# A change to a kernel

A Trainium2 kernel in raw Bass. Each change is traced through the code before it is run; then its result is given, and at the end why.

## The inputs

The reference program's inputs, by name, type and shape:

~~~text
x: float32 [32, 128, 256]
ctx_1024: float32 [32, 128, 256]
mask_BxS2_ik0: int32 [32, 128]
g_xattn: float32 [2]
g_ffn: float32 [2]
L0_ffn_W: float32 [256, 256]
L0_ffn_Wp: float32 [64, 256]
L0_ffn_bp: float32 [64]
L0_ffn_sim: float32 [64, 4]
L0_ffn_temp: float32 [1]
L0_ffn_Wd0: float32 [1, 256]
L0_ffn_Wu0: float32 [256, 1]
L0_ffn_Wd1: float32 [2, 256]
L0_ffn_Wu1: float32 [256, 2]
L0_ffn_Wd2: float32 [4, 256]
L0_ffn_Wu2: float32 [256, 4]
L0_ffn_Wd3: float32 [8, 256]
L0_ffn_Wu3: float32 [256, 8]
L1_xattn_Wq: float32 [256, 256]
L1_xattn_Wk: float32 [256, 256]
L1_xattn_Wv: float32 [256, 256]
L1_xattn_Wo: float32 [256, 256]
L1_ffn_router_w: float32 [256, 8]
L1_ffn_w_in: float32 [8, 256, 256]
L1_ffn_b_in: float32 [8, 256]
L1_ffn_w_out: float32 [8, 256, 256]
L1_ffn_b_out: float32 [8, 256]
~~~

## The kernel

This version passes the check below. Parts that the changes do not touch are left out, as marked.

~~~python
# ... lines 1 to 3 stand in the diff
F32 = mybir.dt.float32
F16 = mybir.dt.float16
U32 = mybir.dt.uint32
I32 = mybir.dt.int32
ALU = mybir.AluOpType
ACT = mybir.ActivationFunctionType
AX = mybir.AxisListType.X
BATCH, S, D = 32, 128, 256
KT = D // 128
NP = BATCH // 2
HEADS, HD = 16, 16
PROJ = 64
# ... lines 16 to 19 left out
NE = 8
PROBS = 2
TOP = 2
TOKENS = BATCH * S
BLK = 256
SUB = BLK // 128
CAP = TOKENS + BLK
TILES = (TOP * TOKENS + NE * (BLK - 1)) // BLK
BLOCKS = SUB * TILES
SPARES = TILES - TOP * TOKENS // BLK
LEFT = BLOCKS * 128
XB, YB, CHUNK = 5, 5, 8
# ... lines 32 to 37 left out
K_CAP, K_ID = 0, NE
K_TRI = K_ID + NE
# ... lines 40 to 45 stand in the diff
J_ORDER = (("k", 1), ("q", 2), ("v", 1))
G_ORDER = (("logits", 5), ("down", 2), ("rank", 5), ("small", 1))
def live(p):
    return range(p, p + 1) if 0 <= p < NP else ()
def prior(order, t, name):
    names = [k for k, _ in order]
    at = t * len(order) + names.index(name) - 1
# ... lines 53 to 62 left out
def build(nc, x, ctx, mask, gates_in, temp, bp, sim, wall, wp, wu, wo, w_in, b_in, w_out, b_out, decay, eye, before,
          routing, y_rows_in, left_rows_in, out):
    st = ExitStack()
    with st:
        def sb(name, shape, dt=F32):
            return st.enter_context(nc.sbuf_tensor(name, shape, dt))
        def bank(name, dt=F32):
            return st.enter_context(nc.psum_tensor(name, [128, 512], dt))
        def sem(name):
            return st.enter_context(nc.semaphore(name))
# ... lines 73 to 78 left out
        wu_f32 = sb("wu_f32", [128, D])
        wu_parts = sb("wu_parts", [128, D], F16)
        small_bias = sb("small_bias", [128, SMALL])
        gates_raw = sb("gates_raw", [128, 4])
        tanh_g = sb("tanh_g", [128, 4])
# ... lines 84 to 93 left out
        temp_t = sb("temp_t", [PROJ, 1])
# ... lines 95 to 98 left out
        xs = sb("xs", [128, BATCH, D])
        route = sb("route", [128, KCOLS])
        before_t = sb("before_t", [128, 128], F16)
        ones16 = sb("ones16", [128, 128], F16)
        gate_all = sb("gate_all", [128, BATCH, TOP])
        rdiff = sb("rdiff", [128, BATCH, NE])
        picks = sb("picks", [128, BATCH * TOP, NE])
# ... lines 106 to 127 stand in the diff
        owner = sb("owner", [128, PLANNED - EARLY])
        table = sb("table", [1, len(LINES), PLANNED], I32)
        bout_t = sb("bout_t", [128, NE, D])
        def two(name, shape, dt=F32):
# ... lines 132 to 138 left out
        outer, front, pairs = sb, ExitStack(), ExitStack()
        def sb(name, shape, dt=F32):
            return pairs.enter_context(nc.sbuf_tensor(name, shape, dt))
        def two(name, shape, dt=F32):
            return [sb(f"{name}{i}", shape, dt) for i in range(2)]
        def right(name, shape, dt=F32):
            return front.enter_context(nc.sbuf_tensor(name, shape, dt, side="right"))
        def right_two(name, shape, dt=F32):
# ... lines 147 to 159 left out
        q_blank = two("q_stack", [128, HEADS * 128])
# ... lines 161 to 168 left out
        rank = two("rank", [128, 3, NE])
# ... lines 170 to 211 left out
        def several(name, n, shape, dt=F32):
# ... lines 213 to 224 left out
        rrec = outer("rrec", [128, BATCH, NE])
        rexp = outer("rexp", [128, BATCH, NE])
        rsum = outer("rsum", [128, BATCH])
        rinv = outer("rinv", [128, BATCH])
# ... lines 229 to 235 stand in the diff
        bank_r = P["R"][:, :].rearrange("p (b d) -> p b d", b=2)
# ... lines 237 to 246 left out
        bank_o = P["O"][:, :].rearrange("p (b d) -> p b d", b=2)
# ... lines 248 to 255 stand in the diff
        s_small_bias = sem("projection_bias_loaded")
        s_const = sem("constants_loaded")
        s_wkv = sem("key_value_weights_loaded")
        s_wrest = sem("small_query_weights_loaded")
# ... lines 260 to 266 stand in the diff
        s_set_p = sem("setup_pool_steps")
        s_set_t = sem("setup_products")
        s_set_a = sem("setup_scalar_steps")
# ... lines 270 to 276 stand in the diff
        s_stats = {k: sem(f"stats_{k}_made") for k in LN}
# ... lines 278 to 320 left out
        s_r = sem("rank_steps")
# ... lines 322 to 327 left out
        s_ew_lo = sem("expert_weights_lo_made")
# ... lines 329 to 334 stand in the diff
        s_xb_t = sem("block_transposed")
# ... lines 336 to 343 left out
        s_y_out = sem("expert_output_made")
# ... lines 345 to 350 stand in the diff
        N_IOTA = 2 * NA + 1 + 4
        scratch = [nc.dram_tensor(f"parts_scratch{i}", (len(KINDS), 128, KT * 256), F16, kind="Internal").ap()
                   for i in range(2)]
        store_x = nc.dram_tensor("store_x", (NE * CAP + SPARES * BLK, WIDE), F32, kind="Internal").ap()
        store_y = nc.dram_tensor("store_y", (AGAIN + LEFT, D), F32, kind="Internal").ap()
# ... lines 356 to 360 left out
        def plan_reader(eng, line, top):
            row_at, known = LINES.index(line), {}
            def load(c):
                regs = [eng.alloc_register(f"{line}_{c + k}") for k in range(CHUNK)]
# ... lines 365 to 371 stand in the diff
            def entry(i, ahead=2):
                for j in (i, i + ahead):
                    if j < PLANNED and j not in known and (j < EARLY or i >= EARLY):
# ... lines 375 to 378 left out
        def _(sp):
# ... lines 380 to 422 left out
            row_at = plan_reader(sp, "row", NE * CAP + (SPARES - 1) * BLK)
            def load_block(i):
# ... lines 425 to 430 left out
                if i == EARLY:
                    for x in range(2):
                        sp.wait_ge(s_scat[x], 16 * 2 * TOP * NP // 2)
                    sp.wait_ge(s_spare, 16 * SPARES)
                if i >= XB:
                    sp.wait_ge(s_xb_t, i - XB + 1)
# ... lines 437 to 442 stand in the diff
                    .then_inc(s_pad, 16)
            def zero_spare(i):
                at = NE * CAP + BLK * i
# ... lines 446 to 497 left out
            load_block(4)
# ... lines 499 to 518 stand in the diff
        def _(pool):
            pool.memset(minus_half[:, :], -0.5).then_inc(s_set_p, 1)
            at = 0
            for a, r in enumerate(RANKS):
                pool.memset(adapter_id[:, :, at:at + r], float(NA - a)).then_inc(s_iota, 1)
# ... lines 524 to 546 left out
            def scatter(p, at):
# ... lines 548 to 550 left out
                if p == 0:
# ... lines 552 to 557 stand in the diff
                pool.indirect_dma_start(store_y, bass.IndirectOffsetOnAxis(y_row[n][:, b:b + 1], 0),
                                        y_out[n][:, b, :], None).then_inc(s_y_kept[n], 16)
            def setup():
                pool.wait_ge(s_set, 3)
                pool.tensor_tensor(sim_inv[:, :], sim_sq[:, :], minus_half[0:PROJ, 0:NA], ALU.pow).then_inc(s_set_p, 1)
# ... lines 563 to 599 left out
# ... lines 600 to 617 stand in the diff
                act.wait_ge(loaded, 16)
                act.activation(w_hi[:, :, c:c + n], w_f32[:, :, c:c + n], ACT.Copy).then_inc(s_whi, 1)
            def hi(k, p, dst):
                act.wait_ge(s_t[k], p + 1)
                act.activation(dst.rearrange("p k (b s) -> p k b s", b=2), bank_t, ACT.Copy).then_inc(s_hi[k], 1)
            def normed(k, p, src, dst):
                q = p % 2
                act.wait_ge(s_shift[k], p + 1)
                for b in range(2):
                    act.activation(dst(b), src(b), ACT.Identity, bias=shift[k][q][:, b:b + 1],
                                   scale=rstd[k][q][:, b:b + 1]).then_inc(s_xn[k], 1)
            def gained(p):
# ... lines 630 to 632 left out
                for b in range(2):
                    act.activation(x1[q][:, b, :], x_in[q][:, b, :], ACT.Identity, bias=shift["A"][q][:, b:b + 1],
                                   scale=ln_gain[q][:, b:b + 1]).then_inc(s_xn["A"], 1)
# ... lines 636 to 692 left out
            def copy_av(p):
                act.wait_ge(s_pv, 4 * (p + 1))
                need(act, s_o, p)
                act.activation(av[:, :, :, :], bank_av, ACT.Copy).then_inc(s_av, 1)
            def gate_ratios():
# ... lines 698 to 703 stand in the diff
                if i >= 2:
                    act.wait_ge(s_h, i - 1)
                act.activation(xb_hi[q][:, :, :], xb_banks[side(i)], ACT.Copy).then_inc(s_xb_hi, 1)
            biases = bin_t[:, :, :].rearrange("p e m -> p (e m)")
            bias_at = plan_reader(act, "bias_at", KT * (NE - 1))
            def gelu(i):
                q, at = i % 2, bias_at(i)
# ... lines 711 to 728 left out
            def small_weights_hi():
                act.wait_ge(s_set, 7)
                weights_hi(s_wrest, C_SMALL, WCOLS - C_SMALL)
# ... lines 732 to 738 stand in the diff
# ... lines 739 to 820 left out
            for i in range(5, TILES + 1):
                if i < TILES:
# ... lines 823 to 828 stand in the diff
                terms = [(l, r) for l, r in zip(lhs, rhs)]
# ... lines 830 to 940 left out
            def transpose_down(t, p):
# ... lines 942 to 948 stand in the diff
# ... lines 949 to 1173 left out
        def _(dve):
            dve.memset(wu_f32[:, :], 0.0).then_inc(s_zero, 1)
            dve.memset(ones[:, :], 1.0).then_inc(s_zero, 1)
# ... lines 1177 to 1186 stand in the diff
            def weights_lo(n, c, w):
                dve.wait_ge(s_whi, n)
                dve.tensor_tensor(w_lo[:, :, c:c + w], w_f32[:, :, c:c + w], w_hi[:, :, c:c + w], ALU.subtract)\
# ... lines 1190 to 1201 left out
            def shifts(k, p):
                q = p % 2
                dve.wait_ge(s_rstd[k], p + 1)
                dve.scalar_tensor_tensor(out=shift[k][q][:, :], in0=mv[k][q][:, :, 0], scalar=-1.0,
                                         in1=rstd[k][q][:, :], op0=ALU.mult, op1=ALU.mult).then_inc(s_shift[k], 1)
            def statistics_a(p):
                dve.wait_ge(s_x[p % 2], 16 * (p // 2 + 1))
                statistics("A", p, lambda b: x_in[p % 2][:, b, :])
# ... lines 1210 to 1216 stand in the diff
            def shifts_a(p):
# ... lines 1218 to 1352 left out
            def rank_rows(p):
                dve.wait_ge(s_rank, p + 1)
                need(dve, s_r, RANK_STEPS * (p - 1) + 1)
                so_far = rank[(p - 1) % 2][:, 2:3, :] if p else route[:, K_CAP:K_CAP + NE].unsqueeze(1)
                dve.tensor_tensor(rank[p % 2][:, :, :], g_rank, so_far.broadcast_to([128, 3, NE]), ALU.add)\
# ... lines 1358 to 1363 stand in the diff
            def slots(p):
                dve.wait_ge(s_r, RANK_STEPS * p + 2)
                need(dve, s_scat[p % 2], 16 * 2 * TOP * (p // 2))
                with nc.allow_low_precision(reason="row numbers are whole"):
                    dve.tensor_reduce(slot_u[p % 2][:, :].rearrange("p (b k) -> p b k", b=2), pick_row[:, :, :, :], AX,
# ... lines 1369 to 1514 stand in the diff
                    ins.then_inc(s_gate, 1)
                def after(n):
                    dve.wait_ge(s_gate, n)
# ... lines 1518 to 1542 left out
            def copy_lo(i):
# ... lines 1544 to 1547 left out
                dve.tensor_tensor(xb_lo[q][:, :, :], xb_banks[side(i)], xb_hi[q][:, :, :], ALU.subtract)                    .then_inc(s_xb_lo, 1)
            def take_rows(i):
                n = i % YB
                dve.wait_ge(s_xb[i % XB], 16 * (i // XB + 1))
# ... lines 1552 to 1558 stand in the diff
# ... lines 1559 to 1564 left out
            out_bias_at = plan_reader(dve, "out_bias_at", D * (NE - 1))
            def add_bias(i):
                n, at = i % YB, out_bias_at(i)
                if i == 0:
                    dve.wait_ge(s_eb, 32)
                if i >= YB:
                    dve.wait_ge(s_y_kept[n], 16 * SUB * (i // YB))
# ... lines 1572 to 1577 stand in the diff
                dve.tensor_tensor((win_lo, wout_lo)[n % 2][:, n // 2, :, :], w_stage[n % 2][:, :, :],
                                  (win_hi, wout_hi)[n % 2][:, n // 2, :, :], ALU.subtract).then_inc(s_ew_lo, 1)
            def similarities():
                dve.wait_ge(s_set_t, 1)
                dve.tensor_scalar(sim_sq[:, :], P["O"][0:PROJ, 0:NA], 1e-24, None, ALU.max).then_inc(s_set, 1)
# ... lines 1583 to 1589 stand in the diff
# ... lines 1590 to 1594 left out
                dve.tensor_copy(small_bias[:, PROJ + RSUM:SMALL], P["O"][:, 16:16 + NA]).then_inc(s_set, 1)
                dve.wait_ge(s_small_bias, 16)
# ... lines 1597 to 1603 stand in the diff
# ... lines 1604 to 1887 left out
            for i in range(7, TILES + 2):
# ... lines 1889 to 1891 left out
                if i - 1 < TILES:
                    hidden_lo(i - 1)
# ... lines 1894 to 1922 stand in the diff
    from concourse.bass_utils import run_bass_kernel_spmd as run
# ... lines 1924 to 1952 left out
    for name, v in arrays.items():
        v = np.ascontiguousarray(v)
        feed[f"in_{name}"] = v
        aps.append(nc.dram_tensor(f"in_{name}", v.shape, mybir.dt.from_np(v.dtype), kind="ExternalInput").ap())
# ... lines 1957 to 1960 left out
~~~

## The check

Each version is built for the chip and then run in the instruction-level simulator with its race detector on. The run must end, and the outputs must be finite and agree with the reference within bounds. A version can fail by a data race, a semaphore race, a deadlock, NaN or inf, wrong values, a read of memory that it has not written, or a refusal by the build. The simulator fills memory that was never written with NaN and refuses most reads of bytes that still belong to an earlier tile.

## Change 1, to the kernel above

~~~diff
--- before.py
+++ after.py
@@ -1,3 +1,4 @@
+import math
 from contextlib import ExitStack
 import concourse.bass as bass
 from concourse import mybir
@@ -40,6 +41,7 @@
 K_THR = K_TRI + NE * NE
 K_BLK = K_THR + NE * (TOKENS // 128)
 EARLY, EARLY_PAIRS = 16, 12
+STAGES = (8, EARLY_PAIRS, 14, NP)
 PLANNED = EARLY + -(-(TILES - EARLY) // CHUNK) * CHUNK
 KCOLS = K_BLK + PLANNED
 T_ORDER = (("T", 1), ("C", 2), ("B", 1), ("E", 4))
@@ -106,22 +108,21 @@
         y_rows = sb("y_rows", [128, NP, 2 * TOP])
         left_rows = sb("left_rows", [128, BLOCKS])
         zeros = sb("zeros", [128, WIDE])
-        count = sb("count", [128, NE])
-        n_blocks = sb("n_blocks", [128, NE])
-        over = sb("over", [128, NE, TOKENS // BLK])
-        ends = sb("ends", [128, NE, NE])
-        end = sb("end", [128, NE])
-        capped = sb("capped", [128, NE + 1])
-        used = sb("used", [128, NE + 1])
-        used_on = sb("used_on", [128, NE])
-        remain = sb("remain", [128, NE])
-        skip = sb("skip", [128, NE])
+        seen = sb("seen", [128, len(STAGES), NE])
+        cuts = sb("cuts", [128, len(STAGES) + 1, NE])
+        added = sb("added", [128, len(STAGES), NE])
+        ahead = sb("ahead", [128, len(STAGES)])
+        end = sb("end", [128, len(STAGES), NE])
+        starts = sb("starts", [128, len(STAGES) * NE + 1])
+        skip = sb("skip", [128, len(STAGES) * NE])
+        capped = sb("capped", [128, 2 * NE + 1])
+        used = sb("used", [128, 2, NE])
+        caps = sb("caps", [128, NE])
         last_end = sb("last_end", [128, NE + 1])
         last_on = sb("last_on", [128, NE])
-        passed = sb("passed", [128, PLANNED - EARLY, NE])
-        skipped = sb("skipped", [128, PLANNED - EARLY, NE])
-        lasts = sb("lasts", [128, PLANNED - EARLY, NE])
+        early_room = sb("early_room", [128, 2 * NE * (2 * 128 * EARLY_PAIRS // BLK + NE) + EARLY * 3 * NE])
         row_sum = sb("row_sum", [128, PLANNED - EARLY])
+        row_at = sb("row_at", [128, PLANNED - EARLY])
         last_sum = sb("last_sum", [128, PLANNED - EARLY])
         again = sb("again", [128, PLANNED - EARLY])
         is_again = sb("is_again", [128, TILES - EARLY, SUB])
@@ -229,7 +230,6 @@
         pick_exp = outer("pick_exp", [128, BATCH, TOP, NE])
         top_exp = outer("top_exp", [128, BATCH, TOP])
         y_got = [outer(f"y_got{i}", [128, 2, TOP * D]) for i in range(PICK_BUFS)]
-        half_sum = [outer(f"half_sum{i}", [128, D]) for i in range(2)]
         result = [outer(f"result{i}", [128, 2, D]) for i in range(PICK_BUFS)]
         names = ["R", "T", "J", "F", "G", "S0", "S1", "O"]
         P = {n: bank(f"ps_{n}") for n in names}
@@ -248,8 +248,7 @@
         xb_banks = [P[n][:, :].rearrange("p (k s) -> p k s", k=KT) for n in ("R", "T")]
         hid_banks = [P[n][:, :].rearrange("p (k s) -> p k s", k=KT) for n in ("F", "S0")]
         y_banks = [P[n][:, :].rearrange("p (b d) -> p b d", b=SUB) for n in ("J", "S1")]
-        s_gates = sem("gates_loaded")
-        s_temp = sem("temperature_loaded")
+        s_gates = sem("gates_and_temperature_loaded")
         s_sim = sem("similarities_loaded")
         s_decay = sem("decay_loaded")
         s_ident = sem("identity_loaded")
@@ -260,7 +259,6 @@
         s_wbase = sem("base_weights_loaded")
         s_wo = sem("output_weights_loaded")
         s_wup = sem("adapter_ups_loaded")
-        s_tanh = sem("gates_tanh_made")
         s_zero = sem("zeroed")
         s_iota = sem("iotas_made")
         s_set = sem("setup_vector_steps")
@@ -270,7 +268,6 @@
         s_keep = sem("mask_compared")
         s_whi = sem("weights_hi_made")
         s_wlo = sem("weights_lo_made")
-        s_up_hi = sem("adapter_ups_hi_made")
         s_up_lo = sem("adapter_ups_lo_made")
         s_x = [sem(f"x_loaded{i}") for i in range(2)]
         s_c = [sem(f"ctx_loaded{i}") for i in range(2)]
@@ -329,6 +326,7 @@
         s_rsig = sem("router_sigmoids_made")
         s_gate = sem("gate_steps")
         s_plan = sem("plan_steps")
+        s_seen = sem("counts_kept")
         s_pad = sem("padding_zeroed")
         s_spare = sem("spare_rows_zeroed")
         s_xb = [sem(f"block_loaded{i}") for i in range(XB)]
@@ -345,6 +343,8 @@
         s_y_kept = [sem(f"expert_output_scattered{i}") for i in range(YB)]
         s_got = [sem(f"outputs_loaded{i}") for i in range(PICK_BUFS)]
         s_half = sem("first_choice_added")
+        s_scaled = sem("second_choice_scaled")
+        s_sum = sem("choices_summed")
         s_fin = sem("output_made")
         s_out = [sem(f"output_stored{i}") for i in range(PICK_BUFS)]
         N_CONST = 5
@@ -365,7 +365,7 @@
                 if c == 0:
                     eng.wait_ge(s_plan, EARLY_STEPS)
                 if c == EARLY:
-                    eng.wait_ge(s_plan, EARLY_STEPS + 2 + PLAN_STEPS)
+                    eng.wait_ge(s_plan, EARLY_STEPS + 1 + PLAN_STEPS)
                 eng.reg_load(regs, table[0:1, row_at, c:c + CHUNK])
                 for k, x in enumerate(regs):
                     known[c + k] = bass.RuntimeValue.of_register_unchecked(x).with_bounds(min_val=0, max_val=top)
@@ -437,6 +437,23 @@
                     sp.wait_ge(s_y_row, i - XB + 1)
                 sp.dma_start(xb[n][:, :, :], store_x[bass.ds(row_at(i, 0), BLK), :]
                              .rearrange("(b p) c -> p b c", b=SUB)).then_inc(s_xb[n], 16)
+            def load_outputs(n):
+                k = n % PICK_BUFS
+                if n == 0 or tiles_of(n) > tiles_of(n - 1):
+                    for i in range(YB):
+                        sp.wait_ge(s_y_kept[i], 16 * SUB * len(range(i, tiles_of(n), YB)))
+                at = LEFT + 2 * n * TOP * 128
+                sp.dma_start(y_got[k][:, :, :], store_y[at:at + 2 * TOP * 128]
+                             .rearrange("(b s k) d -> s b (k d)", b=2, k=TOP)).then_inc(s_got[k], 16)
+            def store_pair(n):
+                k = n % PICK_BUFS
+                if n < 0:
+                    return
+                if n < STREAMED:
+                    sp.wait_ge(s_sum, 2 * n + 2)
+                else:
+                    sp.wait_ge(s_fin, 2 * (n - STREAMED) + 2)
+                sp.dma_start(out[2 * n:2 * n + 2].rearrange("b s d -> s b d"), result[k][:, :, :]).then_inc(s_out[k], 16)
             zero_rows = zeros[:, :].unsqueeze(1).broadcast_to([128, SUB, WIDE])
             def zero_first(e):
                 sp.dma_start(store_x[CAP * e:CAP * e + BLK, :].rearrange("(b p) c -> p b c", b=SUB), zero_rows)\
@@ -499,20 +516,14 @@
             stack_queries(15)
             for i in range(5, TILES):
                 load_block(i)
-            for i in range(YB):
-                sp.wait_ge(s_y_kept[i], 16 * SUB * len(range(i, TILES, YB)))
-            for n in range(NP + PICK_BUFS - 1):
-                if n < NP:
-                    if n >= PICK_BUFS:
-                        sp.wait_ge(s_fin, 2 * (n - PICK_BUFS + 1))
-                    at = LEFT + 2 * n * TOP * 128
-                    sp.dma_start(y_got[n % PICK_BUFS][:, :, :], store_y[at:at + 2 * TOP * 128]
-                                 .rearrange("(b s k) d -> s b (k d)", b=2, k=TOP)).then_inc(s_got[n % PICK_BUFS], 16)
-                m = n - (PICK_BUFS - 1)
-                if m >= 0:
-                    sp.wait_ge(s_fin, 2 * m + 2)
-                    sp.dma_start(out[2 * m:2 * m + 2].rearrange("b s d -> s b d"), result[m % PICK_BUFS][:, :, :])\
-                        .then_inc(s_out[m % PICK_BUFS], 16)
+                if i >= OUT_AT:
+                    store_pair(i - OUT_AT - PICK_BUFS)
+                    load_outputs(i - OUT_AT)
+            for n in range(TILES - OUT_AT, NP):
+                store_pair(n - PICK_BUFS)
+                load_outputs(n)
+            for n in range(NP - PICK_BUFS, NP):
+                store_pair(n)
             for i in range(PICK_BUFS):
                 sp.wait_ge(s_out[i], 16 * NP // PICK_BUFS)
         @block.gpsimd
@@ -552,6 +563,13 @@
                     pool.wait_ge(s_pad, 16 * NE)
                 pool.indirect_dma_start(store_x, bass.IndirectOffsetOnAxis(slot_u[q][:, at:at + 1], 0),
                                         xn_e[q][:, at, :], None).then_inc(s_scat[q], 16)
+            def sum_choices(n):
+                k = n % PICK_BUFS
+                for b in range(2):
+                    pool.wait_ge(s_half, 2 * n + b + 1)
+                    pool.wait_ge(s_scaled, 2 * n + b + 1)
+                    pool.tensor_tensor(result[k][:, b, :], result[k][:, b, :], y_got[k][:, b, D:TOP * D], ALU.add)\
+                        .then_inc(s_sum, 1)
             def keep_block(i, b):
                 n = i % YB
                 pool.wait_ge(s_y_out, i + 1)
@@ -600,18 +618,22 @@
             for i in range(2, TILES):
                 for b in range(SUB):
                     keep_block(i, b)
+                if i > OUT_AT:
+                    sum_choices(i - OUT_AT - 1)
+            for n in range(TILES - OUT_AT - 1, STREAMED):
+                sum_choices(n)
         @block.scalar
         def _(act):
             act.dma_start(decay_t[:, :], decay).then_inc(s_decay, 16)
             act.dma_start(gates_raw[:, :], gates_in.partition_broadcast(128)).then_inc(s_gates, 16)
-            act.dma_start(temp_t[:, :], temp.partition_broadcast(PROJ)).then_inc(s_temp, 16)
+            act.dma_start(temp_t[:, :], temp.partition_broadcast(PROJ)).then_inc(s_gates, 16)
             act.dma_start(sim_t[:, :], sim).then_inc(s_sim, 16)
             act.dma_start(ident[:, :], eye).then_inc(s_ident, 16)
             act.dma_start(bp_col[:, :], bp.rearrange("(p a) -> p a", a=1)).then_inc(s_sim, 16)
             act.dma_start(wp_t[:, :], wp).then_inc(s_sim, 16)
             act.dma_start(small_bias[:, 0:PROJ], bp.partition_broadcast(128)).then_inc(s_small_bias, 16)
-            act.wait_ge(s_gates, 16)
-            act.activation(tanh_g[:, :], gates_raw[:, :], ACT.Tanh).then_inc(s_tanh, 1)
+            act.wait_ge(s_gates, 32)
+            act.activation(tanh_g[:, :], gates_raw[:, :], ACT.Tanh).then_inc(s_set_a, 1)
             act.wait_ge(s_set, 1)
             act.activation(temp_e[:, :], temp_e[:, :], ACT.Exp).then_inc(s_set_a, 1)
             def weights_hi(loaded, c, n):
@@ -698,6 +720,14 @@
                 act.wait_ge(s_e, len(E_ORDER) * NP)
                 act.activation(rsig[:, :, :], rdiff[:, :, :], ACT.Sigmoid).then_inc(s_rsig, 1)
                 act.activation(rsig_n[:, :, :], rdiff[:, :, :], ACT.Sigmoid, scale=-1.0).then_inc(s_rsig, 1)
+            def scale_second(n):
+                k = n % PICK_BUFS
+                act.wait_ge(s_got[k], 16 * (n // PICK_BUFS + 1))
+                if n == 0:
+                    act.wait_ge(s_gate, 8)
+                for b in range(2):
+                    act.activation(y_got[k][:, b, D:TOP * D], y_got[k][:, b, D:TOP * D], ACT.Copy,
+                                   scale=gate_all[:, 2 * n + b, 1:2]).then_inc(s_scaled, 1)
             def copy_hi(i):
                 q = i % 2
                 act.wait_ge(s_xb_t, i + 1)
@@ -732,7 +762,7 @@
                 act.wait_ge(s_ident, 16)
                 act.activation(ident16[:, :], ident[:, :], ACT.Copy).then_inc(s_set_a, 1)
                 act.wait_ge(s_wup, 48)
-                act.activation(wu_parts[:, :], wu_f32[:, :], ACT.Copy).then_inc(s_up_hi, 1)
+                act.activation(wu_parts[:, :], wu_f32[:, :], ACT.Copy).then_inc(s_set_a, 1)
             weights_hi(s_wkv, C_K, C_Q - C_K)
             for t in range(18):
                 for p in live(t - 2):
@@ -823,6 +853,10 @@
                     copy_hi(i)
                 gelu(i - 1)
                 hidden_hi(i - 1)
+                if i >= OUT_AT:
+                    scale_second(i - OUT_AT)
+            for n in range(TILES + 1 - OUT_AT, STREAMED):
+                scale_second(n)
         @block.tensor
         def _(pe):
             def split_mm(o, lhs, rhs, start=True, stop=True, skip=False):
@@ -942,7 +976,7 @@
                 pe.wait_ge(s_down, p + 1)
                 bank_g_free(t, "down")
                 if p == 0:
-                    pe.wait_ge(s_set_a, 2)
+                    pe.wait_ge(s_set_a, 3)
                 for b in range(2):
                     ins = pe.transpose(g_down[:, b, :], down_parts[:, b, :], ident16[:, :])
                 ins.then_inc(s_down_t, 1)
@@ -1177,10 +1211,11 @@
             dve.memset(small_bias[:, PROJ:PROJ + RSUM], 0.0)
             dve.memset(down_parts[:, :, :], 0.0).then_inc(s_zero, 1)
             dve.memset(capped[:, 0:1], 0.0)
-            dve.memset(used[:, NE:NE + 1], 0.0)
+            dve.memset(cuts[:, 0, :], 0.0)
+            dve.memset(starts[:, :], float(NE * CAP // BLK))
             dve.memset(last_end[:, NE:NE + 1], float(NE * CAP + SPARES * BLK + BLK))
             dve.memset(zeros[:, :], 0.0).then_inc(s_zero, 1)
-            dve.wait_ge(s_temp, 16)
+            dve.wait_ge(s_gates, 32)
             dve.tensor_scalar(temp_e[:, :], temp_t[:, :], CLAMP_MAX, None, ALU.min).then_inc(s_set, 1)
             dve.wait_ge(s_sim, 48)
             dve.tensor_tensor(sim_sq[:, :], sim_t[:, :], sim_t[:, :], ALU.mult).then_inc(s_set, 1)
@@ -1210,7 +1245,7 @@
             def gain(p):
                 q = p % 2
                 if p == 0:
-                    dve.wait_ge(s_tanh, 1)
+                    dve.wait_ge(s_set_a, 1)
                 dve.wait_ge(s_rstd["A"], p + 1)
                 dve.tensor_scalar(ln_gain[q][:, :], rstd["A"][q][:, :], tanh_g[:, 0:1], None, ALU.mult)\
                     .then_inc(s_gain, 1)
@@ -1358,6 +1393,9 @@
                     .then_inc(s_r, 1)
             def rank_picked(p):
                 dve.wait_ge(s_r, RANK_STEPS * p + 1)
+                if p + 1 in STAGES:
+                    dve.tensor_tensor(seen[:, STAGES.index(p + 1), :], rank[p % 2][:, 2, :],
+                                      route[:, K_CAP:K_CAP + NE], ALU.subtract).then_inc(s_seen, 1)
                 dve.tensor_tensor(pick_row[:, :, :, :], picks_of(p).rearrange("p (b k) e -> p b k e", b=2),
                                   rank[p % 2][:, 0:2, :].unsqueeze(2)
                                   .broadcast_to([128, 2, TOP, NE]), ALU.mult).then_inc(s_r, 1)
@@ -1369,146 +1407,216 @@
                                       ALU.add).then_inc(s_slot, 1)
             def const(c, n):
                 return route[:, c:c + n]
-            def over_rows(ap, n):
-                return ap.unsqueeze(1).broadcast_to([128, n, NE])
             full_rows = const(K_THR, NE * (TOKENS // 128)).rearrange("p (e j u) -> p e j u", e=NE, u=SUB)[:, :, :, 0]
             tri = const(K_TRI, NE * NE).rearrange("p (a b) -> p a b", a=NE)
+            def rooms(tile, *shapes):
+                at, views = 0, []
+                for shape in shapes:
+                    names = "abc"[:len(shape)]
+                    views.append(tile[:, at:at + math.prod(shape)].rearrange(
+                        f"p ({' '.join(names)}) -> p {' '.join(names)}", **dict(zip(names, shape))))
+                    at += math.prod(shape)
+                return views
+            def over_stages(ap, k):
+                return ap.unsqueeze(1).broadcast_to([128, k, NE])
+            def flat(tile, k):
+                return tile[:, 0:k, :].rearrange("p a e -> p (a e)")
+            def stage_base(k):
+                return starts[:, 0:k * NE].rearrange("p (a e) -> p a e", a=k)
             def early_plan():
                 def step(ins):
                     ins.then_inc(s_plan, 1)
                 def after(n):
                     dve.wait_ge(s_plan, n)
-                n, m = EARLY, TOKENS // BLK - 1
-                now = rank[(EARLY_PAIRS - 1) % 2]
-                dve.wait_ge(s_r, RANK_STEPS * (EARLY_PAIRS - 1) + 1)
-                step(dve.tensor_tensor(count[:, :], now[:, 2, :], const(K_CAP, NE), ALU.subtract))
+                n, m, k = EARLY, 2 * 128 * EARLY_PAIRS // BLK, 2
+                c = k * NE
+                over, gained, passed, beyond = rooms(early_room, (k, NE, m), (k, NE, NE), (n, c), (n, NE))
+                dve.wait_ge(s_seen, k)
+                step(dve.tensor_tensor(over[:, :, :, :], full_rows[:, :, 1:m + 1].unsqueeze(1).broadcast_to([128, k, NE, m]),
+                                       seen[:, 0:k, :].unsqueeze(3).broadcast_to([128, k, NE, m]), ALU.is_le))
                 yield
                 after(1)
-                step(dve.tensor_tensor(over[:, :, 0:m], full_rows[:, :, 1:m + 1],
-                                       count[:, :].unsqueeze(2).broadcast_to([128, NE, m]), ALU.is_le))
+                step(dve.tensor_reduce(cuts[:, 1:k + 1, :], over[:, :, :, :], AX, ALU.add))
                 yield
                 after(2)
-                step(dve.tensor_reduce(n_blocks[:, :], over[:, :, 0:m], AX, ALU.add))
-                yield
+                step(dve.tensor_tensor(added[:, 0:k, :], cuts[:, 1:k + 1, :], cuts[:, 0:k, :], ALU.subtract))
+                after(2)
+                step(dve.tensor_reduce(ahead[:, 0:k], cuts[:, 0:k, :], AX, ALU.add))
+                yield
+                after(2)
+                step(dve.scalar_tensor_tensor(out=stage_base(k), in0=over_stages(const(K_ID, NE), k), scalar=float(CAP // BLK),
+                                              in1=cuts[:, 0:k, :], op0=ALU.mult, op1=ALU.add))
                 after(3)
-                step(dve.tensor_tensor(ends[:, :, :], tri, over_rows(n_blocks[:, :], NE), ALU.mult))
-                yield
-                after(4)
-                step(dve.tensor_reduce(end[:, :], ends[:, :, :], AX, ALU.add))
+                step(dve.tensor_tensor(gained[:, :, :, :], tri.unsqueeze(1).broadcast_to([128, k, NE, NE]),
+                                       added[:, 0:k, :].unsqueeze(2).broadcast_to([128, k, NE, NE]), ALU.mult))
+                yield
+                after(6)
+                step(dve.tensor_reduce(end[:, 0:k, :], gained[:, :, :, :], AX, ALU.add))
                 yield
                 after(5)
-                step(dve.tensor_scalar(skip[:, :], n_blocks[:, :], -1.0, float(CAP // BLK), ALU.mult, ALU.add))
-                yield
-                step(dve.tensor_tensor(passed[:, 0:n, :], over_rows(end[:, :], n), const(K_BLK, n).unsqueeze(2)
-                                       .broadcast_to([128, n, NE]), ALU.is_le))
-                yield
+                step(dve.tensor_tensor(skip[:, 0:c], starts[:, 1:c + 1], starts[:, 0:c], ALU.subtract))
                 after(7)
-                step(dve.tensor_tensor(skipped[:, 0:n, :], passed[:, 0:n, :], over_rows(skip[:, :], n), ALU.mult))
-                yield
-                step(dve.tensor_reduce(owner[:, 0:n], passed[:, 0:n, :], AX, ALU.add))
+                step(dve.tensor_tensor(end[:, 0:k, :], end[:, 0:k, :], ahead[:, 0:k].unsqueeze(2).broadcast_to([128, k, NE]),
+                                       ALU.add))
                 yield
                 after(8)
-                step(dve.tensor_reduce(row_sum[:, 0:n], skipped[:, 0:n, :], AX, ALU.add))
-                yield
+                step(dve.tensor_tensor(skip[:, 0:c], skip[:, 0:c], flat(added, k), ALU.subtract))
                 after(9)
-                for line, scale in (("weights_at", KT * D), ("bias_at", KT), ("out_bias_at", D)):
-                    step(dve.tensor_scalar(table[:, LINES.index(line), 0:n], owner[0:1, 0:n], float(scale), None, ALU.mult))
-                    yield
-                after(10)
+                step(dve.tensor_tensor(passed[:, :, :], flat(end, k).unsqueeze(1).broadcast_to([128, n, c]),
+                                       const(K_BLK, n).unsqueeze(2).broadcast_to([128, n, c]), ALU.is_le))
+                yield
+                after(11)
+                step(dve.tensor_tensor(passed[:, :, :], passed[:, :, :],
+                                       skip[:, 0:c].unsqueeze(1).broadcast_to([128, n, c]), ALU.mult))
+                yield
+                after(9)
+                step(dve.tensor_scalar(capped[:, 1:c + 1], flat(end, k), float(n), None, ALU.min))
+                after(12)
+                step(dve.tensor_reduce(row_sum[:, 0:n], passed[:, :, :], AX, ALU.add))
+                yield
+                after(13)
+                step(dve.tensor_tensor(flat(used, 2), capped[:, 1:c + 1], capped[:, 0:c], ALU.subtract))
+                after(14)
                 step(dve.tensor_tensor(row_sum[:, 0:n], row_sum[:, 0:n], const(K_BLK, n), ALU.add))
                 yield
-                after(14)
-                step(dve.tensor_scalar(table[:, 0, 0:n], row_sum[0:1, 0:n], float(BLK), None, ALU.mult))
-                yield
-                step(dve.tensor_scalar(capped[:, 1:NE + 1], end[:, :], float(n), None, ALU.min))
+                step(dve.tensor_scalar(caps[:, :], const(K_CAP, NE), float(CAP), None, ALU.add))
                 yield
                 after(16)
-                step(dve.tensor_tensor(used[:, 0:NE], capped[:, 1:NE + 1], capped[:, 0:NE], ALU.subtract))
-                yield
-                after(17)
-                step(dve.tensor_scalar(used_on[:, 0:NE], used[:, 1:NE + 1], float(CAP // BLK), None, ALU.add))
+                step(dve.tensor_scalar(row_at[:, 0:n], row_sum[:, 0:n], float(BLK), None, ALU.mult))
+                yield
+                after(18)
+                step(dve.tensor_tensor(beyond[:, :, :], caps[:, :].unsqueeze(1).broadcast_to([128, n, NE]),
+                                       row_at[:, 0:n].unsqueeze(2).broadcast_to([128, n, NE]), ALU.is_le))
+                yield
+                after(18)
+                step(dve.tensor_copy(table[:, 0, 0:n], row_at[0:1, 0:n]))
+                yield
+                after(19)
+                step(dve.tensor_reduce(owner[:, 0:n], beyond[:, :, :], AX, ALU.add))
+                yield
+                after(21)
+                step(dve.tensor_scalar(table[:, LINES.index("weights_at"), 0:n], owner[0:1, 0:n], float(KT * D), None,
+                                       ALU.mult))
+                yield
+                after(21)
+                step(dve.tensor_scalar(table[:, LINES.index("bias_at"), 0:n], owner[0:1, 0:n], float(KT), None,
+                                       ALU.mult))
+                yield
+                after(21)
+                step(dve.tensor_scalar(table[:, LINES.index("out_bias_at"), 0:n], owner[0:1, 0:n], float(D), None,
+                                       ALU.mult))
+                after(15)
+                step(dve.tensor_tensor(cuts[:, 0, :], used[:, 0, :], used[:, 1, :], ALU.add))
                 yield
             def final_plan():
                 def step(ins):
                     ins.then_inc(s_plan, 1)
                 def after(n):
-                    dve.wait_ge(s_plan, EARLY_STEPS + 2 + n)
-                n, late = PLANNED - EARLY, TILES - EARLY
-                now = rank[(NP - 1) % 2]
-                dve.wait_ge(s_r, RANK_STEPS * (NP - 1) + 1)
-                dve.wait_ge(s_plan, EARLY_STEPS + 2)
-                step(dve.tensor_tensor(count[:, :], now[:, 2, :], const(K_CAP, NE), ALU.subtract))
+                    dve.wait_ge(s_plan, EARLY_STEPS + 1 + n)
+                n, late, k = PLANNED - EARLY, TILES - EARLY, len(STAGES)
+                c = k * NE
+                over, gained, passed, beyond, lasts = rooms(q_blank[0], (k, NE, TOKENS // BLK), (k, NE, NE), (n, c),
+                                                            (n, NE), (n, NE))
+                dve.wait_ge(s_seen, k)
+                dve.wait_ge(s_plan, EARLY_STEPS + 1)
+                step(dve.tensor_tensor(over[:, :, :, :], full_rows.unsqueeze(1).broadcast_to([128, k, NE, TOKENS // BLK]),
+                                       seen[:, :, :].unsqueeze(3).broadcast_to([128, k, NE, TOKENS // BLK]), ALU.is_lt))
+                yield
+                step(dve.scalar_tensor_tensor(out=last_end[:, 0:NE], in0=seen[:, k - 1, :], scalar=float(BLK),
+                                              in1=const(K_CAP, NE), op0=ALU.max, op1=ALU.add))
                 yield
                 after(1)
-                step(dve.tensor_tensor(over[:, :, :], full_rows, count[:, :].unsqueeze(2)
-                                       .broadcast_to([128, NE, TOKENS // BLK]), ALU.is_lt))
-                yield
-                step(dve.scalar_tensor_tensor(out=last_end[:, 0:NE], in0=count[:, :], scalar=float(BLK),
-                                              in1=const(K_CAP, NE), op0=ALU.max, op1=ALU.add))
-                yield
+                step(dve.tensor_reduce(cuts[:, 1:, :], over[:, :, :, :], AX, ALU.add))
                 after(2)
-                step(dve.tensor_reduce(n_blocks[:, :], over[:, :, :], AX, ALU.add))
+                step(dve.tensor_tensor(last_on[:, :], last_end[:, 1:NE + 1], last_end[:, 0:NE], ALU.subtract))
                 yield
                 after(3)
-                step(dve.tensor_tensor(last_on[:, :], last_end[:, 1:NE + 1], last_end[:, 0:NE], ALU.subtract))
-                yield
-                after(4)
-                step(dve.tensor_tensor(remain[:, :], n_blocks[:, :], used[:, 0:NE], ALU.subtract))
-                yield
-                step(dve.tensor_tensor(skip[:, :], used_on[:, 0:NE], n_blocks[:, :], ALU.subtract))
-                yield
+                step(dve.tensor_tensor(cuts[:, 1:, :], cuts[:, 1:, :], over_stages(cuts[:, 0, :], k), ALU.max))
+                yield
+                after(5)
+                step(dve.tensor_tensor(added[:, :, :], cuts[:, 1:, :], cuts[:, 0:k, :], ALU.subtract))
+                yield
+                after(5)
+                step(dve.tensor_reduce(ahead[:, :], cuts[:, 0:k, :], AX, ALU.add))
                 after(6)
-                step(dve.tensor_tensor(ends[:, :, :], tri, over_rows(remain[:, :], NE), ALU.mult))
+                step(dve.tensor_tensor(gained[:, :, :, :], tri.unsqueeze(1).broadcast_to([128, k, NE, NE]),
+                                       added[:, :, :].unsqueeze(2).broadcast_to([128, k, NE, NE]), ALU.mult))
+                yield
+                after(5)
+                step(dve.scalar_tensor_tensor(out=stage_base(k), in0=over_stages(const(K_ID, NE), k), scalar=float(CAP // BLK),
+                                              in1=cuts[:, 0:k, :], op0=ALU.mult, op1=ALU.add))
                 yield
                 after(8)
-                step(dve.tensor_reduce(end[:, :], ends[:, :, :], AX, ALU.add))
-                yield
+                step(dve.tensor_reduce(end[:, :, :], gained[:, :, :, :], AX, ALU.add))
                 after(9)
-                step(dve.tensor_tensor(passed[:, :, :], over_rows(end[:, :], n), const(K_BLK, n).unsqueeze(2)
-                                       .broadcast_to([128, n, NE]), ALU.is_le))
+                step(dve.tensor_tensor(skip[:, :], starts[:, 1:], starts[:, 0:c], ALU.subtract))
                 yield
                 after(10)
-                step(dve.tensor_tensor(skipped[:, :, :], passed[:, :, :], over_rows(skip[:, :], n), ALU.mult))
-                yield
-                step(dve.tensor_tensor(lasts[:, :, :], passed[:, :, :], over_rows(last_on[:, :], n), ALU.mult))
-                yield
+                step(dve.tensor_tensor(end[:, :, :], end[:, :, :], ahead[:, :].unsqueeze(2).broadcast_to([128, k, NE]), ALU.add))
                 after(11)
-                step(dve.tensor_reduce(row_sum[:, :], skipped[:, :, :], AX, ALU.add))
+                step(dve.tensor_tensor(skip[:, :], skip[:, :], flat(added, k), ALU.subtract))
                 yield
                 after(12)
+                step(dve.tensor_tensor(passed[:, :, :], flat(end, k).unsqueeze(1).broadcast_to([128, n, c]),
+                                       const(K_BLK + EARLY, n).unsqueeze(2).broadcast_to([128, n, c]), ALU.is_le))
+                yield
+                after(14)
+                step(dve.tensor_tensor(passed[:, :, :], passed[:, :, :], skip[:, :].unsqueeze(1).broadcast_to([128, n, c]), ALU.mult))
+                yield
+                after(15)
+                step(dve.tensor_reduce(row_sum[:, :], passed[:, :, :], AX, ALU.add))
+                yield
+                after(16)
+                step(dve.scalar_tensor_tensor(out=row_sum[:, :], in0=const(K_BLK, n), scalar=cuts[:, 0, 0:1],
+                                              in1=row_sum[:, :], op0=ALU.add, op1=ALU.add))
+                yield
+                after(17)
+                step(dve.tensor_scalar(row_at[:, :], row_sum[:, :], float(BLK), None, ALU.mult))
+                yield
+                after(18)
+                step(dve.tensor_tensor(beyond[:, :, :], caps[:, :].unsqueeze(1).broadcast_to([128, n, NE]),
+                                       row_at[:, :].unsqueeze(2).broadcast_to([128, n, NE]), ALU.is_le))
+                yield
+                after(19)
+                step(dve.tensor_tensor(lasts[:, :, :], beyond[:, :, :], last_on[:, :].unsqueeze(1).broadcast_to([128, n, NE]),
+                                       ALU.mult))
+                yield
+                after(19)
+                step(dve.tensor_reduce(owner[:, :], beyond[:, :, :], AX, ALU.add))
+                yield
+                after(20)
                 step(dve.tensor_reduce(last_sum[:, :], lasts[:, :, :], AX, ALU.add))
                 yield
-                after(13)
-                step(dve.scalar_tensor_tensor(out=row_sum[:, :], in0=const(K_BLK, n), scalar=used[:, 0:1],
-                                              in1=row_sum[:, :], op0=ALU.add, op1=ALU.add))
-                yield
-                after(14)
+                after(21)
+                step(dve.tensor_scalar(owner[:, :], owner[:, :], float(NE - 1), None, ALU.min))
+                after(22)
                 step(dve.tensor_scalar(last_sum[:, :], last_sum[:, :], last_end[:, 0:1], -float(BLK), ALU.add, ALU.add))
                 yield
-                step(dve.tensor_reduce(owner[:, :], passed[:, :, :], AX, ALU.add))
-                yield
-                after(16)
-                step(dve.scalar_tensor_tensor(out=table[:, 0, EARLY:PLANNED], in0=row_sum[0:1, :], scalar=float(BLK),
-                                              in1=last_sum[0:1, :], op0=ALU.mult, op1=ALU.min))
-                yield
-                step(dve.scalar_tensor_tensor(out=again[:, :], in0=row_sum[:, :], scalar=float(BLK), in1=last_sum[:, :],
-                                              op0=ALU.mult, op1=ALU.subtract))
-                yield
-                after(17)
-                step(dve.tensor_scalar(owner[:, :], owner[:, :], float(NE - 1), None, ALU.min))
-                yield
-                after(20)
-                for line, scale in (("weights_at", KT * D), ("bias_at", KT), ("out_bias_at", D)):
-                    step(dve.tensor_scalar(table[:, LINES.index(line), EARLY:PLANNED], owner[0:1, :], float(scale), None,
-                                           ALU.mult))
-                    yield
+                after(24)
+                step(dve.tensor_tensor(table[:, 0, EARLY:PLANNED], row_at[0:1, :], last_sum[0:1, :], ALU.min))
+                yield
+                after(24)
+                step(dve.tensor_tensor(again[:, :], row_at[:, :], last_sum[:, :], ALU.subtract))
+                after(23)
+                step(dve.tensor_scalar(table[:, LINES.index("weights_at"), EARLY:PLANNED], owner[0:1, :], float(KT * D),
+                                       None, ALU.mult))
+                yield
+                after(23)
+                step(dve.tensor_scalar(table[:, LINES.index("bias_at"), EARLY:PLANNED], owner[0:1, :], float(KT),
+                                       None, ALU.mult))
+                yield
+                after(23)
+                step(dve.tensor_scalar(table[:, LINES.index("out_bias_at"), EARLY:PLANNED], owner[0:1, :], float(D),
+                                       None, ALU.mult))
+                yield
+                after(26)
                 step(dve.tensor_tensor(is_again[:, :, :], left_rows[:, 0:SUB].unsqueeze(1).broadcast_to([128, late, SUB]),
                                        again[:, 0:late].unsqueeze(2).broadcast_to([128, late, SUB]), ALU.is_lt))
                 yield
-                after(24)
-                left = left_rows[:, SUB * EARLY:]
-                step(dve.scalar_tensor_tensor(out=left, in0=is_again[:, :, :].rearrange("p i b -> p (i b)"),
-                                              scalar=float(AGAIN), in1=left, op0=ALU.mult, op1=ALU.add))
+                after(30)
+                step(dve.scalar_tensor_tensor(out=left_rows[:, SUB * EARLY:], in0=is_again[:, :, :].rearrange("p i b -> p (i b)"),
+                                              scalar=float(AGAIN), in1=left_rows[:, SUB * EARLY:], op0=ALU.mult,
+                                              op1=ALU.add))
                 yield
             def choice_gates():
                 def step(ins):
@@ -1552,7 +1660,7 @@
                 if i >= YB:
                     dve.wait_ge(s_y_kept[n], 16 * SUB * (i // YB))
                 if i == EARLY:
-                    dve.wait_ge(s_plan, EARLY_STEPS + 2 + PLAN_STEPS)
+                    dve.wait_ge(s_plan, EARLY_STEPS + 1 + PLAN_STEPS)
                 dve.tensor_tensor(y_row[n][:, :].unsqueeze(2), xb[i % XB][:, :, D:WIDE],
                                   left_rows[:, SUB * i:SUB * i + SUB].unsqueeze(2), ALU.max).then_inc(s_y_row, 1)
             def hidden_lo(i):
@@ -1572,6 +1680,22 @@
                 dve.wait_ge(s_y, i + 1)
                 dve.tensor_tensor(y_out[n][:, :, :], y_banks[side(i)], out_biases[:, bass.ds(at, D)].unsqueeze(1)
                                   .broadcast_to([128, SUB, D]), ALU.add).then_inc(s_y_out, 1)
+            def add_first(n, b):
+                k = n % PICK_BUFS
+                dve.wait_ge(s_got[k], 16 * (n // PICK_BUFS + 1))
+                if n == 0 and b == 0:
+                    dve.wait_ge(s_gate, 8)
+                if n >= PICK_BUFS:
+                    dve.wait_ge(s_out[k], 16 * (n // PICK_BUFS))
+                dve.scalar_tensor_tensor(out=result[k][:, b, :], in0=y_got[k][:, b, 0:D],
+                                         scalar=gate_all[:, 2 * n + b, 0:1], in1=xs[:, 2 * n + b, :], op0=ALU.mult,
+                                         op1=ALU.add).then_inc(s_half, 1)
+            def add_second(n, b):
+                k = n % PICK_BUFS
+                dve.wait_ge(s_half, 2 * n + b + 1)
+                dve.scalar_tensor_tensor(out=result[k][:, b, :], in0=y_got[k][:, b, D:TOP * D],
+                                         scalar=gate_all[:, 2 * n + b, 1:2], in1=result[k][:, b, :], op0=ALU.mult,
+                                         op1=ALU.add).then_inc(s_fin, 1)
             early, final, gates = early_plan(), final_plan(), choice_gates()
             def matrix_lo(n):
                 dve.wait_ge(s_ew_hi, n + 1)
@@ -1583,7 +1707,7 @@
                 dve.tensor_scalar(bp_wide[:, :], ones[:, :], bp_col[:, 0:1], None, ALU.mult).then_inc(s_set, 1)
             def scaled_similarities():
                 dve.wait_ge(s_set_p, 2)
-                dve.wait_ge(s_set_a, 1)
+                dve.wait_ge(s_set_a, 2)
                 dve.scalar_tensor_tensor(out=sim_n[:, :], in0=sim_t[:, :], scalar=temp_e[:, 0:1], in1=sim_inv[:, :],
                                          op0=ALU.mult, op1=ALU.mult).then_inc(s_set, 1)
             def small_weights():
@@ -1597,7 +1721,7 @@
             def constants():
                 dve.wait_ge(s_const, 16 * N_CONST)
                 dve.tensor_scalar(keep_all[:, :], mask_i[:, :], 0, None, ALU.not_equal).then_inc(s_keep, 1)
-                dve.wait_ge(s_up_hi, 1)
+                dve.wait_ge(s_set_a, 4)
                 dve.tensor_tensor(wu_parts[64:96, :], wu_f32[64:96, :], wu_parts[64:96, :], ALU.subtract)\
                     .then_inc(s_up_lo, 1)
             for t in range(17):
@@ -1894,29 +2018,27 @@
                 add_bias(i - 2)
                 if EARLY + 4 <= i < EARLY + 12:
                     next(gates)
-            dve.wait_ge(s_gate, 8)
-            for n in range(BATCH):
-                pair, b = n // 2, n % 2
-                got = y_got[pair % PICK_BUFS]
-                dve.wait_ge(s_got[pair % PICK_BUFS], 16 * (pair // PICK_BUFS + 1))
-                dve.scalar_tensor_tensor(out=half_sum[b][:, :], in0=got[:, b, 0:D], scalar=gate_all[:, n, 0:1],
-                                         in1=xs[:, n, :], op0=ALU.mult, op1=ALU.add).then_inc(s_half, 1)
-                dve.wait_ge(s_half, n + 1)
-                if pair >= PICK_BUFS:
-                    dve.wait_ge(s_out[pair % PICK_BUFS], 16 * (pair // PICK_BUFS))
-                dve.scalar_tensor_tensor(out=result[pair % PICK_BUFS][:, b, :], in0=got[:, b, D:TOP * D],
-                                         scalar=gate_all[:, n, 1:2], in1=half_sum[b][:, :], op0=ALU.mult,
-                                         op1=ALU.add).then_inc(s_fin, 1)
+                if OUT_AT <= i < OUT_AT + STREAMED:
+                    add_first(i - OUT_AT, 0)
+                    add_first(i - OUT_AT, 1)
+            for n in range(STREAMED, NP):
+                for b in range(2):
+                    add_first(n, b)
+                    add_second(n, b)
 KINDS = ("k_hi", "k_lo", "q_hi", "q_lo")
 STACKS = {"k": 4, "q": 8}
 G_DOWN, G_LOGITS, G_RANK = 192, 320, 336
 B_ORDER = ("logits", "max", "diff", "code", "ratio", "win", "exp", "picked", "sum", "down", "top", "gated", "hi")
 E_ORDER = ("max", "max", "index", "index", "picks", "diff")
 RANK_STEPS = 2
-EARLY_STEPS, PLAN_STEPS = 16, 25
+EARLY_STEPS, PLAN_STEPS = 24, 31
 AGAIN = LEFT + TOP * TOKENS
 LINES = ("row", "weights_at", "bias_at", "out_bias_at")
 PICK_BUFS = 4
+STREAMED, OUT_AT = 11, 30
+def tiles_of(pair):
+    stage = min(n for n in STAGES if n > pair)
+    return max(EARLY + NE, 2 * stage + NE - 1)
 def kernel(**inputs):
     import numpy as np
     import concourse.bacc as bacc
~~~

### Trace

1. Hunks in order.
- `import math`; `STAGES = (8, 12, 14, 16)`.
- Plan tiles replaced by `seen`, `cuts`, `added`, `ahead`, `end`, `starts`, `skip`, `capped`, `used`, `caps`, `early_room`, `row_at`. `half_sum` removed.
- Semaphores: `s_temp`, `s_tanh`, `s_up_hi` removed; `s_seen`, `s_scaled`, `s_sum` added. `s_gates` now counts two DMAs; `s_set_a` gets two more increments.
- Plan wait becomes `EARLY_STEPS + 1 + PLAN_STEPS`.
- SP: `load_outputs` and `store_pair` from block 30. Pool: `sum_choices`. Scalar: `scale_second`.
- Vector: `seen` copies, both plans rewritten, `add_first`/`add_second`, new tail.
- Constants: 24, 31, `STREAMED` 11, `OUT_AT` 30, `tiles_of`.

2. Sizes. TILES = (8192 + 2040)//256 = 39, PLANNED = 40, SPARES = 7. Removed plan tiles are 834 floats and added ones 974, so growth is 560 bytes per partition before padding, against 2 KiB removed with `half_sum`. The total cannot be formed from the printed lines. Semaphore count is unchanged, three for three.

3. `s_set_a`. The scalar order is tanh 1, exp 2, `ident16` 3, `wu_parts` 4. Waits are `gain` 1, `scaled_similarities` 2, `transpose_down` 3, `constants` 4. Each names its producer, and the Trainium skill's PSUM page calls the ScalarE queue strict FIFO. `s_gates` is waited at 32 by both readers, the full total of both loads. The exp waits for `s_set` 1, made by Vector after `s_gates` 32, with no cycle.

4. Early plan counts. Steps: over 1, cuts 2, added 3, ahead 4, base 5, gained 6, end 7, skip 8, end+ahead 9, skip-added 10, passed 11, times skip 12, capped 13, row_sum 14, used 15, row_sum+K 16, caps 17, row_at 18, beyond 19, table row 20, owner 21, tables 22 to 24, `cuts[:, 0, :]` 25. All four table lines are written by 24, and `EARLY_STEPS + 1` = 25 covers the cuts. Waits: skip reads the base, `after(5)`; 12 needs 10 and 11, `after(11)`; 19 needs 17 and 18, `after(18)`; 25 needs 15. Yields come to 18, equal to the old 18, so unprinted `next(early)` calls still exhaust it.

5. Final plan counts. Steps: over 1, last_end 2, cuts 3, last_on 4, max 5, added 6, ahead 7, gained 8, base 9, end 10, skip 11, end+ahead 12, skip-added 13, passed 14, product 15, row_sum 16 and 17, row_at 18, beyond 19, lasts 20, owner 21, last_sum 22, owner min 23, last_sum 24, row 25, again 26, tables 27 to 29, is_again 30, left 31. PLAN_STEPS is 31. Yields are 25, as before. The same-engine read-after-writes each have a wait: 11 has `after(9)`, 15 `after(14)`, 25 `after(24)`, 30 `after(26)`, 31 `after(30)`. The Trainium skill's VectorE page warns that its DRAIN does not protect such reads; these waits do.

6. Views. `early_room`: 16·(12+8)+384 = 704; rooms take 192+128+256+128 = 704. Final rooms in `q_blank[0]`: 512+256+768+192+192 = 1920 of 2048. `starts` has 33 columns; the early plan writes 0:16 and reads column 16, the memset 136, and the final plan keeps column 32 at 136. `capped` needs 17 and has 17, column 0 set to zero.

7. Does `q_blank[0]` still have a user in the final plan? Its last stack is pair 14; the plan waits `s_seen` 4, made after `s_rank` of pair 15, so PE has passed the scores of pair 14. Whether `pairs` is closed and its space given to later `outer` tiles such as `rrec` stands in left-out lines, as does `rsig`'s place. No printed line shows a conflict.

8. Does waiting on `s_seen` stall Vector on itself? The old plan needed `rank_rows(15)` and `rank_rows(11)`; the new one needs `rank_picked`. If a `next` stands before `rank_picked(11)` or `(15)`, Vector would hang. The call order is left out; nothing printed places it wrongly. The `seen` copy is issued before the picked product, hence before `rank_rows(p+2)` rewrites that slot.

9. Values. Early: 12 pairs give 6144 picks, so at least 17 full blocks for 16 places. Row of block i is `starts[j+1] + i - end[j]` after passing j; the skips telescope to that. Final: `ahead[0]` = sum of used = 16, so `end` is absolute and is compared with `K_BLK + EARLY`; the base adds `cuts[:, 0, 0:1]` to 0..23. Past the end the row becomes 136 + excess, the spare region. Owner counts `caps <= row_at` and is clipped to 7. `K_ID` holding 0..7 is unprinted, though its name agrees.

10. `tiles_of`: 24 for pairs 0-7, 31 for 8-11, 35 for 12-13, 39 for 14-15. Stage 8 has rounded-up blocks at most 23; with used blocks maxed in, each expert exceeds its used count by at most one, so 16+8 = 24. Stage 12 gives 24+7 = 31. The loads therefore read only finished rows. Later scatters write other rows, since slid rows are diverted to AGAIN.

11. Could `s_y_kept` be met by other increments? For n = 0, sem 0 waits 160 (tiles 0,5,10,15,20). Tile 25's scatters need `add_bias(25)`, which waits `16 * SUB * 5` = 160 first. Only older scatters can raise it to 160.

12. Output buffers. `load_outputs(4)` follows `store_pair(0)`, which waits `s_sum` 2; that follows `s_half` 2 and `s_scaled` 2, so every reader of slot 0 is done. `add_first(4)` waits `s_out[0]` 16. At n = 15, `store_pair(11)` waits `s_fin` 2, after both readers. Stores: 0-4 in the loop, 5-11 next, 12-15 last, four per `s_out`.

13. Cycles between engines. Vector at i ends with `add_first(i-30)`, needing SP iteration i, which needs `sum(i-34)` on Pool iteration i-3, which needs `add_bias(i-3)`, made at Vector i-1. For i = 38: sum 4, Pool 35, Vector 37. Scalar iteration i needs tile i-3, whose gelu was at i-2. Tail: Vector i = 40 does n = 10, scalar tail does n = 10, Pool tail 8 to 10; each count is 11. This leaves one block of lookahead before a cycle; the unprinted start of the Vector loop pairs with `copy_lo` and a guard `if i - 1 < TILES`, which suggests none is used.

14. Operand legality. The Pool add has only SBUF operands. `scale_second` uses `ACT.Copy` with a [128,1] fp32 scale, which the ScalarE page permits as a pointer operand. Plan operands have at most three free dimensions, like `pick_row`. `row_at` is shadowed only locally in SP and `plan_reader`.

15. Weighing. No printed fault remains. The riskiest new access is the `y_got` load while scatters still run; the `s_y_kept` wait over `tiles_of(n)` closes it. Residual risks are the unprinted placement around `q_blank[0]` and the place of the plan calls. The forecast is a pass.

Verdict before the run: it passes the check (chance of passing: 73 in 100).

### Result

The version passed the check. It also gave the right result on a Trainium2 chip.

## Why change 1 passed

A near version read memory that it had not written, or went out of bounds:

~~~text
RuntimeError: Attempt to read data for sbuf tensor starts (id: 47) accessed memory that's partially uninitialized
~~~

From that version to this one:

~~~diff
--- before.py
+++ after.py
@@ -1213,5 +1213,5 @@
             dve.memset(capped[:, 0:1], 0.0)
             dve.memset(cuts[:, 0, :], 0.0)
-            dve.memset(starts[:, len(STAGES) * NE:], float(NE * CAP // BLK))
+            dve.memset(starts[:, :], float(NE * CAP // BLK))
             dve.memset(last_end[:, NE:NE + 1], float(NE * CAP + SPARES * BLK + BLK))
             dve.memset(zeros[:, :], 0.0).then_inc(s_zero, 1)
~~~

The easiest break was in `early_plan`, where k = 2 and c = 16. `stage_base(k)` writes only `starts[:, 0:16]`, yet `starts[:, 1:c + 1]` reads columns 1 to 16. Column 16 is one past that write; `final_plan` fills it only later, with k = 4.

`dve.memset(starts[:, :], float(NE * CAP // BLK))` keeps the read right by putting 136 in all 33 columns. In the near version the memset began at `len(STAGES) * NE`, so it wrote column 32 alone. Its message names `starts` and "partially uninitialized", which fits columns 1 to 15 written and 16 not. It prints no instruction, but every use of `starts` stands in the diff, and that subtraction is the only one that reads a column not yet written.

The deciding rule, no read of unwritten memory, comes from the check and the message. The value in column 16 does not steer the early plan: 24 pairs' halves of 256 picks leave at least 17 full blocks, so the last `end` exceeds every index below 16 and its `passed` is 0. On a chip, finite leftover would multiply to 0, while a leftover NaN or inf could spoil `row_sum`; the near version on a chip is not run.

`final_plan` needs only column 32 beyond its own 32, which both versions set.

The trace in hindsight. Step 6 decided it: "writes 0:16 and reads column 16, the memset 136". Step 15 ranked the `y_got` load as riskiest instead; that is a ranking, with its closing wait correctly read. The recounts hold: 834 and 974 floats, 704, 1920 of 2048, 25 and 31 steps, 18 and 25 yields, and 24, 31, 35, 39 blocks. Steps 7, 8, 9 and 13 rested partly on left-out lines: tile placement around `q_blank[0]`, the plan call order, `K_ID` contents and the Vector loop's opening. The simulator pass shows no conflict or hang there in its run; the chip run separately gave the right result.

To carry over. When a shared tile is filled for k stages but read one column past them, check that the initial memset covers that boundary column for every k used, not just for the largest.
